# A change to a kernel

A Trainium2 kernel in raw Bass. Each change is traced through the code before it is run; then its result is given, and at the end why.

## The inputs

From the reference program:

~~~python
kernel_name = 'mk_flamingo_gated_d1_seqx_r4_0a0707'
~~~

The reference program's inputs, by name, type and shape:

~~~text
x: float32 [4, 1024, 256]
ctx_768: float32 [4, 154, 192]
mask_BxS2_bk0: bool [4, 154]
g_xattn: float32 [1]
g_ffn: float32 [1]
L0_xattn_W_q: float32 [256, 512]
L0_xattn_W_k: float32 [192, 512]
L0_xattn_W_v: float32 [192, 512]
L0_xattn_W_o: float32 [512, 256]
L0_xattn_b_o: float32 [256]
L0_ffn_gate_w: float32 [32, 256]
L0_ffn_e_bias: float32 [32]
L0_ffn_up_w: float32 [32, 128, 256]
L0_ffn_down_w: float32 [32, 256, 128]
L0_ffn_shared_up_w: float32 [512, 256]
L0_ffn_shared_down_w: float32 [256, 512]
~~~

## The kernel

This version passes the check below. Parts that the changes do not touch are left out, as marked.

~~~python
from contextlib import ExitStack
import concourse.bass as bass
from concourse import mybir
F32 = mybir.dt.float32
BF16 = mybir.dt.bfloat16
I32 = mybir.dt.int32
U32 = mybir.dt.uint32
U8 = mybir.dt.uint8
ALU = mybir.AluOpType
ACT = mybir.ActivationFunctionType
AX_X = mybir.AxisListType.X
P = 128
EPS = 1e-5
BIG = 3.0e38
MASKED = 2.0 ** 100
RSQRT_MAGIC = 1597463007.0
ROUTED_SCALE = 2.5
N_TOK, D = 4096, 256
NB, J = 4, 154
NH, DH, INNER = 8, 64, 512
KC, MC = D // P, INNER // P
NE, NG, GE, TOPG, TOPK = 32, 8, 4, 4, 6
NT = N_TOK // P
TB = 4
NBLK = NT // TB
JP = 160
NCH = NH * JP // P
BANK_H = (3, 2, 3)
BANK_0 = (0, 3, 5)
HALVES = ((0, 4), (1, 5), (2, 6), (3, 7))
REGION = N_TOK + P
N_TILES = 224
N_PAIRS = N_TILES // 2
DUMMY = NE * REGION
KEY_0, V_SIZE = 32, INNER + 2 * P
WIN = KEY_0 + P + DH
V_AT = NT * D
K_AT = V_AT + NB * V_SIZE
PROB_AT = K_AT + MC * NB * J
Q_AT = PROB_AT + NCH * P
ATT_AT = Q_AT + MC * P
TAIL = NE * 512
MAPS = ([("k", 0, m) for m in range(MC)] + [("v", 0, 0), ("v", 0, 1)] + [("k", 1, m) for m in range(MC)]
        + [("v", b, n) for b in range(1, NB) for n in range(2)])
MAP_BANKS = (0, 1, 2, 3, 6, 5, 3, 5, 6, 7, 3, 5, 5, 5, 5, 5)
HEAD_MAPS = 6
MAP_SLOT = {0: (6, 7, 8, 9), 1: (10, 11), 2: (12,), 3: (13,), 4: (14,), 5: (15,)}
HEADS_BANK = (7, 6)
CHUNKS = (1, 2, 3, 6, 7, 8, 0, 4, 5, 9)
LOWER_KEYS = ((0, 1, INNER), (1, 1, INNER + P), (2, 3, 2 * P), (1, 2, 3 * P), (0, 0, 0), (3, 4, P))
UPPER_KEYS = ((2, 2, 2 * P), (1, 1, 3 * P), (2, 3, INNER), (3, 3, INNER + P), (0, 0, 0), (3, 4, P))
C_EYE, C_IOTA, C_BASE, C_TRI, C_CUM, C_TILE, C_EXP, C_SEG, C_PAD, C_DST = 0, 128, 160, 192, 320, 448, 672, 673, 674, 675
C_UP = C_DST + TB * TOPK
WARM = 56
AHEAD, STORE_LAG = 8, 15
R_ID, R_W, R_TO, R_BASE, ROW = D, D + TOPK, D + 2 * TOPK, D + 3 * TOPK, D + 3 * TOPK + 2
GAP, FULL = 5, 3
DVE_NORM = tuple(t for t in range(10, NT) if t % 4 in (2, 3))
ACT_NORM = tuple(t for t in range(10, NT) if t % 4 in (0, 1))
ROW_0 = DUMMY - TOPK * N_TOK
EARLY, EARLY_PAIRS, XT_EARLY = 10, 14, 16
SEG_END = (EARLY, EARLY, 12, 16, 20, 24, 28, 30, 31, NT)
NSEG = len(SEG_END)
NTAB = -(-NSEG // 4)
C_ALL = C_UP + 4 * NTAB
TABLES = [(4 * a, min(4, NSEG - 4 * a) * NE) for a in range(NTAB)]
DONE = [-(-((TOPK * P * t + NE * (P - 1)) // P) // 2) for t in SEG_END[:-1]]
assert (TOPK * P * EARLY - NE * (P - 1)) // P >= 2 * EARLY_PAIRS
PART_READY = {0: DONE[1], EARLY: DONE[2], 12: DONE[3], 16: DONE[4], 20: DONE[5], 24: DONE[6]}
PART_LOAD = {DONE[1] + 5 + 11 * t // 5: t for t in range(24)}
PART_LOAD.update({DONE[6] + 5 + 2 * i: 24 + i for i in range(4)})
STORED = sum(p + STORE_LAG < N_PAIRS for p in PART_LOAD)
N_EARLY, N_LAST = len(PART_LOAD), NT - SEG_END[6]
LATE = [(i, s) for i in range(FULL, NBLK) for s in range(8) if i >= GAP or s >= 4][:-2 * TB]
SHARED_STEP = {10 + 11 * k // 3: task for k, task in enumerate(LATE)}
LAST = NBLK - 1
def flamingo_block(nc, x, x_t, ctx_t, mask, g_xattn, g_ffn, w_q, w_k, w_v, w_o, b_o, gate_t, e_bias,
                   w_sh, w_moe, consts, out):
    x_tiles = x.rearrange("(t p) d -> p t d", p=P)
    out_tiles = out.rearrange("(t p) d -> t p d", p=P)
    rows = nc.dram_tensor("routed_rows", [DUMMY + NE * P + P, ROW], F32, kind="Internal").ap()
    parts = nc.dram_tensor("token_parts", [TOPK * N_TOK + N_TILES * P, D], F32, kind="Internal").ap()
    part_tiles = parts[0:TOPK * N_TOK, :].rearrange("(t p k) d -> t p (k d)", p=P, k=TOPK)
    with ExitStack() as ctx:
        def sb(name, shape, dt):
            return ctx.enter_context(nc.sbuf_tensor(name, shape, dt))
        def sem(name):
            return ctx.enter_context(nc.semaphore(name))
        ps = ctx.enter_context(nc.psum_tensor("ps", [P, 8, 512], F32))
        x_all = sb("x_all", [P, NT, D], F32)
# ... lines 91 to 97 left out
        up_sh = w_shared[:, 0:1024].rearrange("p (c s n) -> p c s n", c=KC, s=4)
# ... lines 99 to 143 left out
        x2t = [a.rearrange("p (c n) -> p c n", c=KC) for a in (
            hid_0[:, 0:1024], hid_0[:, 1024:2048], mid[:, 0:1024], mid[:, 1024:2048], mid[:, 2048:3072],
            mid[:, 12 * ROW:12 * ROW + 1024], mid[:, 12 * ROW + 1024:12 * ROW + 2048], att[:, 2816:3840])]
        sums = big[:, 512:512 + N_LAST * TOPK * D].rearrange("p (r k d) -> p r k d", r=N_LAST, k=TOPK)
        parts_sb = [a.rearrange("p (k d) -> p k d", k=TOPK) for a in (
            big[:, TAIL:TAIL + TOPK * D], big[:, TAIL + TOPK * D:TAIL + 2 * TOPK * D],
            x_n2[:, :, :].rearrange("p t d -> p (t d)")[:, 0:TOPK * D])]
# ... lines 151 to 193 left out
        cum = sb("cum", [P, NTAB], F32)
        excl = sb("excl", [P, NTAB], F32)
        skip = sb("skip", [P, NTAB], F32)
        row_i = sb("row_i", [1, N_TILES], I32)
        exp_i = sb("exp_i", [1, N_TILES], I32)
        end_i = sb("end_i", [1, NE], I32)
        used = x_n1[:, 0, 0:N_TILES + 16]
        need_i = sb("need_i", [1, 8], I32)
        flat = hid[:, :, :, :].rearrange("p a s n -> p (a s n)")
        wk, wv, wq, wo = [flat[:, i * 1024:(i + 1) * 1024].rearrange("p (c n) -> p c n", c=n)
                          for i, n in enumerate((2, 2, KC, MC))]
        ctx_w = mid[:, 0:2 * NB * WIN].rearrange("p (c b w) -> p c b w", c=2, b=NB)
        s_x = [sem(f"x_loaded_{i}") for i in range(4)]
        s_xt = [sem(f"x_t_loaded_{i}") for i in range(4)]
# ... lines 208 to 249 left out
        s_relu = sem("shared_relu")
# ... lines 251 to 254 left out
        s_acc2 = sem("late_shared_added")
# ... lines 256 to 271 left out
        s_need = sem("used_pairs_counted")
# ... lines 273 to 276 left out
        s_xts = sem("rows_t")
        s_ewu = sem("expert_up_weights_copied")
        s_eht = sem("expert_hidden_t")
        s_ey = [sem(f"expert_out_by_{e}") for e in ("act", "dve")]
        s_pick = sem("row_weights_ready")
        s_ys = [sem(f"expert_out_scattered_{i}") for i in range(8)]
        s_pl = [sem(f"parts_loaded_{i}") for i in range(3)]
        s_pl2 = [sem(f"late_parts_loaded_{i}") for i in range(N_LAST)]
        s_fin = sem("tile_finished")
        s_st = sem("output_stored")
        norm_sets = [x_n2[:, 0:TB, :], x_n2[:, TB:2 * TB, :], x_n2b, x_n2c]
        def normed_blk(b):
            return norm_sets[b % 3 if b < NBLK - 1 else 3]
        def normed(t):
            return normed_blk(t // TB)[:, t % TB, :]
        def x2t_bank(b, j):
            return 5 if j == 0 else 4
        def down_bank(t):
            return 4 if t >= NT - TB and t % 2 else 5
        def up_bank(i, s):
            return 4 if i < LAST else s
        def ring_row(p):
            return ring[:, p % AHEAD, :, :] if p % AHEAD < 6 else ring_end[:, p % AHEAD - 6, :, :]
        def xt(p):
            return xt_early[p % 2] if p < XT_EARLY else xt_late[:, p % 2, :]
        block = ctx.enter_context(nc.Block())
        def saved(eng, g):
            return (g + 2) // 2 if eng == 0 else (g + 1) // 2
        @block.sync
        def _(sp):
            def load_x(i):
                sp.dma_start(x_all[:, 8 * i:8 * i + 8, :], x_tiles[:, 8 * i:8 * i + 8, :]).then_inc(s_x[i], 16)
            def load_x_t(i):
                sp.dma_start(xt_in[:, 8 * i:8 * i + 8, :, :], x_t[:, 8 * i:8 * i + 8, :, :]).then_inc(s_xt[i], 16)
            def load_ctx(b):
                for c in range(2):
                    sp.dma_start(ctx_w[:, c, b:b + 2, KEY_0:KEY_0 + J],
                                 ctx_t[:, c, b * J:(b + 2) * J].rearrange("p (b j) -> p b j", b=2)).then_inc(s_ctx[b // 2], 16)
# ... lines 315 to 336 left out
            def pad_ends(q):
                sp.load(regs[q % 4], end_i[0:1, 4 * q:4 * q + 4])
                for j in range(4):
                    at = sp.snap(regs[q % 4][j], min_val=0, max_val=DUMMY)
                    sp.dma_start(rows[bass.ds(at, P), :], pad_row[:]).then_inc(s_zf, 16)
# ... lines 342 to 347 left out
            def load_rows(p):
                if p % 2 == 0:
                    sp.load(regs[p // 2 % 4], row_i[0:1, 2 * p:2 * p + 4])
                if p >= AHEAD:
                    sp.wait_ge(s_rt, p - AHEAD + 1)
                    sp.wait_ge(s_pick, (p - AHEAD) // 2 + 1)
                for j in range(2):
                    at = sp.snap(regs[p // 2 % 4][p % 2 * 2 + j], min_val=0, max_val=DUMMY + NE * P)
                    sp.dma_start(ring_row(p)[:, j, :], rows[bass.ds(at, P), :]).then_inc(s_ld[p % AHEAD], 16)
            def store(t):
                sp.wait_ge(s_fin, t + 1)
                sp.dma_start(out_tiles[t], x_all[:, t, :]).then_inc(s_st, 16)
            for p in range(N_PAIRS):
                if p == 2048 // (2 * ROW):
                    pad_ends(6)
                    sp.wait_ge(s_up, 4 * 5)
                if p == 8:
                    pad_ends(5)
                if p == 11:
                    pad_ends(7)
                if p == EARLY_PAIRS:
                    for i in range(3):
                        sp.wait_ge(s_sca[i], 16 * 24 * len(range(i, NBLK, 3)))
                    sp.wait_ge(s_zf, 16 * (NE + 1))
                load_rows(p)
                if p - STORE_LAG in PART_LOAD:
                    store(PART_LOAD[p - STORE_LAG])
            sp.wait_ge(s_need, 1)
            need = [sp.value_load(need_i[0:1, j:j + 1], min_val=32 * (N_PAIRS - NE // 2) // 8, max_val=32 * N_PAIRS // 8)
                    for j in range(8)]
            for j in range(8):
                sp.wait_ge(s_ys[j], need[j])
            for i in range(N_LAST):
                sp.dma_start(sums[:, i, :, :].rearrange("p k d -> p (k d)"), part_tiles[NT - N_LAST + i]).then_inc(s_pl2[i], 16)
            for u in range(STORED, NT - N_LAST):
                store(u)
            sp.wait_ge(s_st, 16 * NT)
        @block.gpsimd
        def _(pool):
# ... lines 387 to 400 left out
            def add_bias(t):
                pool.wait_ge(s_var, t // 2 + 1)
                nc.gpsimd.tensor_tensor(x_all[:, t, :], x_all[:, t, :], bias_o[:], ALU.add).then_inc(s_xb, 1)
            for t in range(8):
                add_bias(t)
            def normalise(T):
                pool.wait_ge(s_rs, T + 1)
                p3 = prob[T % 3].rearrange("p (h j) -> p h j", h=NH)[:, :, 0:J]
                nc.gpsimd.tensor_tensor(p3, p3, rsum[:, T % 2, :].unsqueeze(2).broadcast_to([P, NH, J]),
                                        ALU.mult).then_inc(s_pn, 1)
            def scatter(i):
                t, k = i // TOPK, i % TOPK
                if t % TB == 0 and k == 0:
                    pool.wait_ge(s_slot, t // TB + 1)
                nc.gpsimd.indirect_dma_start(
                    rows, bass.IndirectOffsetOnAxis(ap=slots[:, t, k:k + 1], axis=0), normed(t), None
                ).then_inc(s_sca[t // TB % 3], 16)
# ... lines 418 to 440 left out
            def two_rows(i):
                scatter(i)
                scatter(i + 1)
            first = (NT + 2 - 11) * TOPK
            two_rows(first)
            pool.wait_ge(s_rk, NBLK - 1)
            two_rows(first + 2)
            pool.wait_ge(s_up, 4)
# ... lines 449 to 459 left out
            two_rows(first + 16)
            pool.wait_ge(s_x2p, NBLK)
            two_rows(first + 18)
            pool.wait_ge(s_lg, NBLK)
            two_rows(first + 20)
            pool.wait_ge(s_lt, NBLK)
            two_rows(first + 22)
            pool.wait_ge(s_up, 11)
# ... lines 468 to 471 left out
            two_rows(first + 28)
            pool.wait_ge(s_rk, NBLK)
            two_rows(first + 30)
            pool.wait_ge(s_dn, 4)
# ... lines 476 to 497 left out
            for p in range(N_PAIRS):
                pool.wait_ge(s_ey[p % 2], p // 2 + 1)
                for j in range(2):
                    nc.gpsimd.indirect_dma_start(
                        parts, bass.IndirectOffsetOnAxis(ap=place[:, p // 2 % 8, p % 2 * 2 + j:p % 2 * 2 + j + 1], axis=0),
                        y_sb[p % 8][:, j * D:(j + 1) * D], None,
                        bounds_check=bound, oob_is_err=False).then_inc(s_ys[p % 8], 16)
        @block.scalar
        def _(act):
            A = nc.scalar
# ... lines 508 to 514 left out
            def save_q(T):
                act.wait_ge(s_hq, T + 1)
                A.activation(q_t[T % 2].rearrange("p m n -> p (m n)"), ps[:, 4, :], ACT.Copy).then_inc(s_q, 1)
            def save_map(g):
                kind, b, n = MAPS[g]
                act.wait_ge(s_mp, g + 1)
                if kind == "k":
                    A.activation(k_all[:, n, 2 * b * J:2 * (b + 1) * J], ps[:, MAP_BANKS[g], 0:2 * J], ACT.Copy,
                                 scale=DH ** -0.5).then_inc(s_ma, 1)
                else:
                    w = 2 * P if n else INNER
                    A.activation(v_all[b][:, INNER * n:INNER * n + w], ps[:, MAP_BANKS[g], 0:w], ACT.Copy).then_inc(s_ma, 1)
# ... lines 527 to 535 left out
            def exps(T, q):
                if q < 2:
                    act.wait_ge(s_max, 2 * T + q + 1)
                if q == 0 and T >= 3:
                    act.wait_ge(s_ptp, 2 * T - 4)
                for i in range(BANK_H[q]):
                    h = BANK_0[q] + i
                    ins = A.activation(prob[T % 3][:, h * JP:h * JP + J], ps[:, q, i * J:(i + 1) * J], ACT.Exp,
                                       bias=nmax[:, T % 2, h:h + 1], scale=rstd1[:, T:T + 1], accum_out=esum[:, T % 2, h:h + 1])
                ins.then_inc(s_exp, 1)
            def normalise(T):
                act.wait_ge(s_rs, T + 1)
                for h in range(NH):
                    p1 = prob[T % 3][:, h * JP:h * JP + J]
                    ins = A.activation(p1, p1, ACT.Copy, scale=rsum[:, T % 2, h:h + 1])
                ins.then_inc(s_pna, 1)
            def save_prob_t(T, g):
                if g <= 1:
                    act.wait_ge(s_ptp, 2 * T + g + 1)
                if g == 0 and T >= 1:
                    act.wait_ge(s_hq, T + 4)
                n = 256 if g == 2 else 512
                A.activation(prob_t[:, 512 * g:512 * g + n], ps[:, (3, 6, 3)[g], 0:n], ACT.Copy).then_inc(s_pt, 1)
            def save_heads(T):
                act.wait_ge(s_hq, T + 5)
                A.activation(att_t.rearrange("p (a n) -> p a n", a=2), ps[:, HEADS_BANK[1]:HEADS_BANK[0] + 1, D:2 * D],
                             ACT.Copy).then_inc(s_at, 1)
            def hidden(i, s):
                act.wait_ge(s_up, 4 * i + s + 1)
                if s == 0 and i >= 2:
                    act.wait_ge(s_dn, 2 * (i - 1))
                h = h_shared[i][:, s, :]
                A.activation(h, ps[:, s, :], ACT.Relu).then_inc(s_relu, 1)
                act.drain()
                A.activation(h, h, ACT.Square).then_inc(s_h, 1)
            def hidden_late(i, s):
                act.wait_ge(s_up, 4 * i + s + 1)
                if s == 0:
                    act.wait_ge(s_dn2, 4 * (i - FULL))
                h = h_late[:, s, :]
                A.activation(h, ps[:, up_bank(i, s), :], ACT.Relu).then_inc(s_relu, 1)
                act.drain()
                A.activation(h, h, ACT.Square).then_inc(s_h, 1)
            def save_x2t(b, j):
                act.wait_ge(s_x2p, b + 1)
                if b == NBLK - 1:
                    act.wait_ge(s_av, NT)
                A.activation(x2t[b][:, :, 256 * j:256 * j + 256].rearrange("p c (t n) -> p c t n", t=2),
                             ps[:, x2t_bank(b, j), :].rearrange("p (t c n) -> p c t n", t=2, c=KC), ACT.Copy).then_inc(s_x2t, 1)
            def logits_exp(b):
                act.wait_ge(s_lg, b + 1)
                if b >= 1:
                    act.wait_ge(s_lt, b)
                A.activation(exp_t[:], ps[:, 5, 0:P], ACT.Exp, scale=-1.0).then_inc(s_le, 1)
# ... lines 590 to 633 left out
            def save_rows_t(p):
                act.wait_ge(s_rt, p + 1)
                if p == 0:
                    act.wait_ge(s_sca[2], 16 * 24 * 2)
                if p == XT_EARLY:
                    act.wait_ge(s_sca[1], 16 * 24 * 3)
                A.activation(xt(p), ps[:, p % 2, :], ACT.Copy).then_inc(s_xts, 1)
            regs = [[act.alloc_register(f"act_exp_{i}_{j}") for j in range(4)] for i in range(2)]
            def copy_up(p):
                if p == 0:
                    act.wait_ge(s_row, 1)
                    for i in range(3):
                        act.wait_ge(s_we[i], 16)
                if p % 2 == 0:
                    act.load(regs[p // 2 % 2], exp_i[0:1, 2 * p:2 * p + 4])
                for j in range(2):
                    e = act.snap(regs[p // 2 % 2][p % 2 * 2 + j], min_val=0, max_val=NE - 1)
                    ins = A.activation(w_up[p % 2][:, j, :], w_exp[:, bass.ds(e, 1), 0:256].rearrange("p a n -> p (a n)"), ACT.Copy)
                ins.then_inc(s_ewu, 1)
            def save_out(p):
                act.wait_ge(s_ed, p + 1)
                act.wait_ge(s_pick, p // 2 + 1)
                if p == 6:
                    act.wait_ge(s_sca[1], 16 * 24 * 2)
                if p >= 8:
                    act.wait_ge(s_ys[p % 8], 32 * (p // 8))
                for j in range(2):
                    ins = A.activation(y_sb[p % 8][:, j * D:(j + 1) * D], ps[:, 6, j * D:(j + 1) * D], ACT.Copy,
                                       scale=pair_w[:, p // 2 % 8, j, 0:1])
                ins.then_inc(s_ey[0], 1)
            def load_parts(t):
                if t in PART_READY:
                    for i in range(8):
                        act.wait_ge(s_ys[i], 32 * -(-(PART_READY[t] - i) // 8))
                if t == 0:
                    act.wait_ge(s_dn2, 4)
                if t >= 3:
                    act.wait_ge(s_fin, t - 2)
                for k in range(0, TOPK, 2):
                    act.dma_start(parts_sb[t % 3][:, k:k + 2, :].rearrange("p k d -> p (k d)"),
                                  part_tiles[t][:, k * D:(k + 2) * D]).then_inc(s_pl[t % 3], 16)
            for p in range(2):
                save_rows_t(p)
                copy_up(p)
            for p in range(N_PAIRS + 2):
                if p + 2 < N_PAIRS:
                    save_rows_t(p + 2)
                    copy_up(p + 2)
                if p >= 2 and p % 2 == 0:
                    save_out(p - 2)
                if p in SHARED_STEP and SHARED_STEP[p][1] < 4:
                    hidden_late(*SHARED_STEP[p])
                if p in PART_LOAD:
                    load_parts(PART_LOAD[p])
            for s in range(4):
                hidden_late(LAST, s)
            for t in range(NT - N_LAST, NT):
                act.wait_ge(s_fin, t + 1)
                act.dma_start(out_tiles[t], x_all[:, t, :]).then_inc(s_st, 16)
        @block.vector
        def _(dve):
            V = nc.vector
            def newton(var, y, a, half, tmp):
                V.tensor_scalar(a, var, EPS, None, ALU.add)
                V.tensor_scalar(half, var, EPS, -0.5, ALU.add, ALU.mult)
                dve.drain()
                V.tensor_scalar(tmp.bitcast(I32), a.bitcast(I32), 1, None, ALU.logical_shift_right)
                dve.drain()
                V.tensor_scalar(y.bitcast(I32), tmp.bitcast(I32), -1.0, RSQRT_MAGIC, ALU.mult, ALU.add)
# ... lines 703 to 710 left out
            def constants():
                dve.wait_ge(s_const, 16 * 6)
                dve.wait_ge(s_tanh, 1)
                dve.wait_ge(s_mrow, 16)
                V.tensor_scalar(mask_bf[:].rearrange("p b j -> p (b j)"), mask_u8, -1.0, MASKED / DH, ALU.add, ALU.mult).then_inc(s_mask, 1)
                V.tensor_copy(tri_bf[:], cst[:, C_TRI:C_TRI + P])
                V.tensor_scalar(bias_o[:], bias_o[:], tanh_g[:, 0:1], None, ALU.mult)
                dve.wait_ge(s_clr, 1)
                V.memset(pad_row[:, R_BASE:R_BASE + 1], 1.0).then_inc(s_ready, 1)
            def stats(t):
                dve.wait_ge(s_x[t // 8], 16)
                for i in range(2):
                    ins = V.bn_stats(st1[:, t % 4 + i, :], x_all[:, t + i, :])
                ins.then_inc(s_var, 1)
                dve.drain()
                for i in range(2):
                    V.bn_aggr(mv1[:, t + i, :], st1[:, t % 4 + i, :])
            def norm_in_scale(a, b):
                dve.drain()
                n = slice(a, b)
                newton(mv1[:, n, 1], rstd1[:, n], nwt[:, 0, n], nwt[:, 1, n], nwt[:, 2, n])
            def save_map(g):
                kind, b, n = MAPS[g]
                dve.wait_ge(s_mp, g + 1)
                if kind == "k":
                    V.tensor_scalar(k_all[:, n, 2 * b * J:2 * (b + 1) * J], ps[:, MAP_BANKS[g], 0:2 * J], DH ** -0.5, None,
                                    ALU.mult).then_inc(s_mv, 1)
                else:
                    w = 2 * P if n else INNER
                    V.tensor_copy(v_all[b][:, INNER * n:INNER * n + w], ps[:, MAP_BANKS[g], 0:w]).then_inc(s_mv, 1)
# ... lines 741 to 751 left out
            def maxima(T, q):
                if q == 0:
                    dve.wait_ge(s_sc, T + 1)
                h, n = BANK_0[q], BANK_H[q]
                V.tensor_reduce(nmax[:, T % 2, h:h + n], ps[:, q, 0:n * J].rearrange("p (a j) -> p a j", a=n),
                                op=ALU.max, axis=AX_X, negate=True)
            def scale_maxima(T, a, b):
                dve.drain()
                V.tensor_scalar(nmax[:, T % 2, a:b], nmax[:, T % 2, a:b], rstd1[:, T:T + 1], None, ALU.mult).then_inc(s_max, 1)
            def invert(T):
                dve.wait_ge(s_exp, 3 * T + 3)
                V.reciprocal(rsum[:, T % 2, :], esum[:, T % 2, :]).then_inc(s_rs, 1)
            def normalise(T):
                p3 = prob[T % 3].rearrange("p (h j) -> p h j", h=NH)[:, :, 0:J]
                V.tensor_tensor(p3, p3, rsum[:, T % 2, :].unsqueeze(2).broadcast_to([P, NH, J]), ALU.mult).then_inc(s_pnv, 1)
            def residual_add(T):
                dve.wait_ge(s_av, T + 1)
                dve.wait_ge(s_xb, T + 1)
                V.tensor_tensor(x_all[:, T, :], ps[:, 7, 0:D], x_all[:, T, :], ALU.add).then_inc(s_x1, 1)
            def residual_stats(T):
                dve.drain()
                V.bn_stats(st2[:], x_all[:, T, :])
                dve.drain()
                V.bn_aggr(mv2[:, T % (2 * TB), :], st2[:])
            def norm_out(b):
# ... lines 777 to 808 left out
                for _ in range(2):
# ... lines 810 to 814 left out
                    dve.drain()
                if 3 <= b < NBLK - 1:
                    dve.wait_ge(s_x2p, b - 2)
                    dve.wait_ge(s_sca[b % 3], 16 * 24 * (b // 3))
                for i in range(TB):
                    T = TB * b + i
                    V.tensor_scalar(normed(T)[:, 0:D], x_all[:, T, :], mv[:, i, 0:1], rstd2[:, i:i + 1],
                                    ALU.subtract, ALU.mult).then_inc(s_xn2, 1)
            def add_shared(i, h):
                dve.wait_ge(s_dn, 2 * i + h + 1)
                x2 = x_all[:, TB * i + 2 * h:TB * i + 2 * h + 2, :].rearrange("p t d -> p (t d)")
                V.scalar_tensor_tensor(x2, ps[:, 6 + h, :], tanh_g[:, 1:2], x2, ALU.mult, ALU.add).then_inc(s_acc, 1)
            def add_late(t, done=None):
                dve.wait_ge(s_dn2, t - TB * FULL + 1)
                V.scalar_tensor_tensor(x_all[:, t, :], ps[:, down_bank(t), t % 2 * D:(t % 2 + 1) * D], tanh_g[:, 1:2], x_all[:, t, :],
                                       ALU.mult, ALU.add).then_inc(done or s_acc2, 1)
            first, other, low, chosen = [grp[:, i, :, :] for i in range(4)]
            def router_scores(b):
                dve.wait_ge(s_lt, b + 1)
                V.tensor_scalar(score[:].rearrange("p t e -> p (t e)"), ps[:, 5, 0:P], 1.0, None, ALU.add)
                dve.drain()
                V.reciprocal(score[:], score[:])
                dve.drain()
                V.tensor_tensor(biased[:], score[:], bias_e[:].unsqueeze(1).broadcast_to([P, TB, NE]), ALU.add)
# ... lines 839 to 926 left out
            for T in range(NT + 3):
# ... lines 928 to 950 left out
                if T % 4 == 2 and T >= 6:
                    norm_out((T - 6) // 4)
                if T % 4 == 0 and T >= 8:
                    router_select((T - 8) // 4)
                if T < NT:
                    invert(T)
                for g in MAP_SLOT.get(T, ()):
                    if g % 2:
                        save_map(g)
                if T == 2:
                    norm_in_scale(4, 16)
                if T == 7:
                    norm_in_scale(16, NT)
                if T % 4 == 3 and T >= 7:
                    router_scores((T - 7) // 4)
            add_shared(0, 0)
            add_shared(0, 1)
            router_scores(7)
# ... lines 969 to 998 left out
            for a, (_, n) in enumerate(TABLES):
                V.scalar_tensor_tensor(inside[0:n, a, 0:N_TILES], cst[0:n, C_TILE:C_TILE + N_TILES], cum[0:n, a:a + 1],
                                       inside[0:n, a, 0:N_TILES], ALU.is_lt, ALU.mult).then_inc(s_pst, 1)
            dve.wait_ge(s_tab, 1)
            V.tensor_tensor(tile_key[:], tile_key[:], ps[:, 5, 0:N_TILES], ALU.add)
            V.tensor_copy(exp_i[:], ps[0:1, 5, 256:256 + N_TILES])
            dve.drain()
            V.tensor_scalar(row_i[:], tile_key[0:1, :], -1.0, None, ALU.add).then_inc(s_row, 1)
            V.tensor_scalar(used[0:1, 0:N_TILES], tile_key[0:1, :], DUMMY + 0.5, None, ALU.is_lt)
            V.tensor_scalar(used[0:1, N_TILES:N_TILES + 8], iota_e[0:1, 0:8], -2.0, 15.0, ALU.mult, ALU.add)
            dve.drain()
            V.tensor_reduce(used[0:1, N_TILES + 8:N_TILES + 9], used[0:1, 0:N_TILES], op=ALU.add, axis=AX_X)
            dve.drain()
            V.tensor_scalar(need_i[:], used[0:1, N_TILES:N_TILES + 8], used[0:1, N_TILES + 8:N_TILES + 9], None, ALU.add)
            dve.drain()
            V.tensor_scalar(need_i[:], need_i[:], 4, None, ALU.logical_shift_right)
            dve.drain()
            V.tensor_scalar(need_i[:], need_i[:], 32.0, None, ALU.mult).then_inc(s_need, 1)
            add_shared(2, 0)
            add_shared(2, 1)
            def pick_rows(q):
                for p in (2 * q, 2 * q + 1):
                    dve.wait_ge(s_ld[p % AHEAD], 32 * (p // AHEAD + 1))
                    if q >= 8:
                        dve.wait_ge(s_ys[p % 8], 32 * (p // 8 - 1))
                at = 2 * q % AHEAD
                r = (ring[:, at:at + 2, :, :] if at < 6 else ring_end).rearrange("p a j d -> p (a j) d")
# ... lines 1026 to 1035 left out
            def relu_square(p):
                dve.wait_ge(s_eu, p + 1)
                h, r = ps[:, 2 + p % 2, 0:256], relu[p % 2]
                V.tensor_scalar(r, h, 0.0, None, ALU.max)
                dve.drain()
                V.scalar_tensor_tensor(h_t[p % 3], h, 0.0, r, ALU.max, ALU.mult).then_inc(s_eht, 1)
            def save_out(p):
                dve.wait_ge(s_ed, p + 1)
                if p == 7:
                    dve.wait_ge(s_sca[2], 16 * 24 * 2)
                if p >= 8:
                    dve.wait_ge(s_ys[p % 8], 32 * (p // 8))
                w = pair_w[:, p // 2 % 8, 2:4, 0]
                V.tensor_tensor(y_sb[p % 8].rearrange("p (j d) -> p j d", j=2),
                                ps[:, 7, :].rearrange("p (j d) -> p j d", j=2),
                                w.unsqueeze(2).broadcast_to([P, 2, D]), ALU.mult).then_inc(s_ey[1], 1)
            def add_parts(t, step):
                g = parts_sb[t % 3]
                if step == 0:
                    dve.wait_ge(s_pl[t % 3], 48 * (t // 3 + 1))
                    V.tensor_tensor(g[:, 0:3, :], g[:, 0:3, :], g[:, 3:6, :], ALU.add)
                elif step == 1:
                    V.tensor_tensor(g[:, 0, :], g[:, 0, :], g[:, 1, :], ALU.add)
                    V.tensor_tensor(x_all[:, t, :], x_all[:, t, :], g[:, 2, :], ALU.add)
                else:
                    V.tensor_tensor(x_all[:, t, :], x_all[:, t, :], g[:, 0, :], ALU.add).then_inc(s_fin, 1)
            for p in range(N_PAIRS + 2):
                if p < N_PAIRS:
# ... lines 1064 to 1070 left out
                for step in (2, 1, 0):
                    if p - 3 - step in PART_LOAD:
                        add_parts(PART_LOAD[p - 3 - step], step)
                        dve.drain()
            for p, t in PART_LOAD.items():
                for step in range(3):
                    if p + 3 + step > N_PAIRS + 1:
                        add_parts(t, step)
                        dve.drain()
            for i in range(N_LAST):
                t = NT - N_LAST + i
                g = sums[:, i, :, :]
                dve.wait_ge(s_pl2[i], 16)
                V.tensor_tensor(g[:, 0:3, :], g[:, 0:3, :], g[:, 3:6, :], ALU.add)
                dve.drain()
                V.tensor_tensor(g[:, 0, :], g[:, 0, :], g[:, 1, :], ALU.add)
                V.tensor_tensor(x_all[:, t, :], x_all[:, t, :], g[:, 2, :], ALU.add)
                dve.drain()
                V.tensor_tensor(x_all[:, t, :], x_all[:, t, :], g[:, 0, :], ALU.add)
                dve.drain()
            for t in range(NT - N_LAST, NT):
                add_late(t, s_fin)
        @block.tensor
        def _(pe):
            M = nc.tensor.matmul
            pe.wait_ge(s_ones, 1)
            for i in range(WARM):
                M(ps[:, 4, 0:P], ones_bf[:], ones_bf[:], start=True, stop=True)
            pe.wait_ge(s_clr, 1)
            pe.wait_ge(s_wk, 16)
            def queries(T):
                if T % 8 == 0:
                    pe.wait_ge(s_xt[T // 8], 16)
                if T >= 1:
                    pe.wait_ge(s_q, T)
                if T >= 9 and T % TB == 1:
                    pe.wait_ge(s_x2t, 2 * ((T - 9) // TB) + 2)
                for m in range(MC):
                    for c in range(KC):
                        ins = M(ps[:, 4, m * P:(m + 1) * P], wq[:, c, m * P:(m + 1) * P], xt_in[:, T, c, :],
                                start=c == 0, stop=c == KC - 1, skip_group_check=True)
                return ins
            def two_heads(h, c):
                return wv[:, c, :].rearrange("p (g n) -> p g n", g=2)[:, :, h * DH:(h + 1) * DH]
            def map_half(b, bank, half, h, key, at, c):
                return M(ps[half * DH:(half + 1) * DH, bank, at:at + P], ctx_w[:, c, b, KEY_0 + key:KEY_0 + key + DH], two_heads(h, c),
                         start=c == 0, stop=c == 1, skip_group_check=True)
            def values_map(b, bank):
                for h, key, at in ((0, 0, 0), (3, KEY_0, P)):
                    for c in range(2):
                        M(ps[:, bank, at:at + P], ctx_w[:, c, b, KEY_0 + key:KEY_0 + key + P], two_heads(h, c), start=c == 0,
                          stop=c == 1, skip_group_check=True)
                for h, low, high, at in ((2, DH, 0, 2 * P), (1, KEY_0 + DH, KEY_0, 3 * P)):
                    for c in range(2):
                        map_half(b, bank, 0, h, low, at, c)
                        ins = map_half(b, bank, 1, h, high, at, c)
                return ins
            def ends_map(b, bank):
                for h, key, at in ((0, P, 0), (1, -KEY_0, P)):
                    for c in range(2):
                        map_half(b, bank, 0, h, key, at, c)
                        ins = map_half(b, bank, 1, h + 2, key, at, c)
                return ins
# ... lines 1134 to 1164 left out
            def bank_free(T, q):
                if T >= 1:
                    pe.wait_ge(s_exp, 3 * T - 2 + q)
            def mask_row(b, q):
                r = slice(0, DH) if q == 0 else slice(DH, 2 * DH)
                return M(ps[:, q, 0:BANK_H[q] * J].rearrange("p (h j) -> p h j", j=J), ones_bf[r, :],
                         mask_bf[r, b:b + 1, :].broadcast_to([DH, BANK_H[q], J]), start=True, stop=False,
                         skip_group_check=True)
            def head(T, m, half):
                b = T // (NT // NB)
                h = HALVES[m][half]
                q = 0 if h < BANK_0[1] else 1 if h < BANK_0[2] else 2
                r = slice(half * DH, (half + 1) * DH)
                at = (h - BANK_0[q]) * J
                return M(ps[:, q, at:at + J], q_t[T % 2][r, m, :], k_all[r, m, b * J:(b + 1) * J], start=False, stop=True,
                         skip_group_check=True)
# ... lines 1181 to 1214 left out
            def head_piece(T, q, rows, piece, start, stop=False):
                h, c, at = piece
                n, at = CHUNKS.index(5 * q + c) * P, at + q * DH
                return M(ps[h % 2 * DH:(h % 2 + 1) * DH, HEADS_BANK[q], D + h // 2 * P:D + (h // 2 + 1) * P],
                         v_all[T // (NT // NB)][rows, at:at + DH], prob_t[rows, n:n + P], start=start, stop=stop, skip_group_check=True)
            def heads_out(T):
# ... lines 1221 to 1224 left out
                for i in range(0, 6, 2):
                    head_piece(T, 0, lower, LOWER_KEYS[i], i == 0)
                    head_piece(T, 0, lower, LOWER_KEYS[i + 1], i == 0)
                    if i != 2:
                        pe.wait_ge(s_pt, 3 * T + (2 if i == 0 else 3))
                    head_piece(T, 1, upper, UPPER_KEYS[i], i == 0)
                    ins = head_piece(T, 1, upper, UPPER_KEYS[i + 1], i == 0)
# ... lines 1232 to 1239 left out
            def attn_out(T):
                pe.wait_ge(s_at, T + 1)
                if T == 0:
                    pe.wait_ge(s_wos, 1)
                for m in range(MC):
                    ins = M(ps[:, 7, 0:D], att_t[:, (m + 2) % MC * P:((m + 2) % MC + 1) * P], wo[:, m, :], start=m == 0, stop=m == MC - 1,
                            skip_group_check=True)
                ins.then_inc(s_av, 1)
            def normed_2_t(b, j):
# ... lines 1249 to 1253 left out
                for i in range(2):
                    T = TB * b + 2 * j + i
# ... lines 1256 to 1260 left out
            def logits(b):
                pe.wait_ge(s_x2t, 2 * b + 2)
                for c in range(KC):
                    for i in range(TB):
                        ins = M(ps[i * NE:(i + 1) * NE, 5, 0:P], gate_w[:, c, :], x2t[b][:, c, i * P:(i + 1) * P],
                                start=c == 0, stop=c == KC - 1, skip_group_check=True)
                ins.then_inc(s_lg, 1)
            def logits_t(b):
                pe.wait_ge(s_le, b + 1)
                nc.tensor.transpose(ps[:, 5, 0:P], exp_t[:], ident).then_inc(s_lt, 1)
            def ranks(b):
                pe.wait_ge(s_sel, b + 1)
                if b >= 1:
                    pe.wait_ge(s_slot, b)
                o = ps[:, 5, 0:P].rearrange("p (t e) -> p t e", t=TB)
                M(o, tri_bf[:], sel[:], start=True, stop=False, skip_group_check=True)
                M(o, ones_bf[:], live.unsqueeze(1).broadcast_to([P, TB, NE]), start=False, stop=False, skip_group_check=True)
                for i in range(TB - 1):
                    ins = M(o[:, i + 1:TB, :], ones_bf[:], sel[:, i:i + 1, :].broadcast_to([P, TB - 1 - i, NE]),
                            start=False, stop=i == TB - 2, skip_group_check=True)
                ins.then_inc(s_rk, 1)
            def up(i, s):
# ... lines 1283 to 1289 left out
                if i >= 1:
                    pe.wait_ge(s_relu, 4 * i + s - 3)
                for c in range(KC):
                    ins = M(ps[:, s, :], up_sh[:, c, s, :], x2t[i][:, c, :], start=c == 0, stop=c == KC - 1)
                ins.then_inc(s_up, 1)
            def down(i, h):
                if h == 0:
                    pe.wait_ge(s_h, 4 * i + 4)
                if i == 0:
                    pe.wait_ge((s_at, s_x1)[h], NT)
                else:
                    pe.wait_ge(s_acc, 2 * i - 1 + h)
                for t in (2 * h, 2 * h + 1):
                    for s in range(4):
                        ins = M(ps[:, 6 + h, t % 2 * D:(t % 2 + 1) * D], h_shared[i][:, s, t * P:(t + 1) * P], down_sh[:, s, :],
                                start=s == 0, stop=s == 3, skip_group_check=True)
                ins.then_inc(s_dn, 1)
            def up_late(i, s):
                if s == 0:
                    pe.wait_ge(s_x2t, 2 * i + 2)
                if i < LAST:
                    pe.wait_ge(s_relu, 4 * i + s)
                for c in range(KC):
                    ins = M(ps[:, up_bank(i, s), :], up_sh[:, c, s, :], x2t[i][:, c, :], start=c == 0, stop=c == KC - 1)
                ins.then_inc(s_up, 1)
            def down_late(t):
                if t % TB == 0:
                    pe.wait_ge(s_h, t + TB)
                if t > NT - TB + 1:
                    pe.wait_ge(s_fin, t - 1)
                elif TB * FULL < t <= NT - TB:
                    pe.wait_ge(s_acc2, t - TB * FULL)
                h = h_odd if t // TB == FULL else h_late
                for s in range(4):
                    ins = M(ps[:, down_bank(t), t % 2 * D:(t % 2 + 1) * D], h[:, s, t % TB * P:(t % TB + 1) * P], down_sh[:, s, :],
                            start=s == 0, stop=s == 3, skip_group_check=True)
                ins.then_inc(s_dn2, 1)
            for T in range(NT + 3):
                if T < NT:
                    scores(T)
                elif T == NT + 1:
                    for s in range(3):
                        up(0, s)
# ... lines 1333 to 1378 left out
            down(2, 0)
            pe.wait_ge(s_slot, NBLK)
            for a, (s, n) in enumerate(TABLES):
                for i in range(2):
# ... lines 1383 to 1413 left out
            def rows_t(p):
                pe.wait_ge(s_ld[p % AHEAD], 32 * (p // AHEAD + 1))
                if p == 0:
                    pe.wait_ge(s_relu, 4 * GAP)
                for j in range(2):
                    for c in range(KC):
                        ins = nc.tensor.transpose(ps[:, p % 2, j * 256 + c * P:j * 256 + (c + 1) * P],
                                                  ring_row(p)[:, j, c * P:(c + 1) * P], ident)
                return ins
            def expert(p, j):
                return pe.snap(regs[p // 2 % 2][p % 2 * 2 + j], min_val=0, max_val=NE - 1)
            def expert_up(p):
                pe.wait_ge(s_xts, p + 1)
                pe.wait_ge(s_ewu, p + 1)
                if p >= 2:
                    pe.wait_ge(s_eht, p - 1)
                for j in range(2):
                    for c in range(KC):
                        ins = M(ps[:, 2 + p % 2, j * P:(j + 1) * P], w_up[p % 2][:, j, c * P:(c + 1) * P],
                                xt(p)[:, j * 256 + c * P:j * 256 + (c + 1) * P],
                                start=c == 0, stop=c == KC - 1, skip_group_check=True)
                return ins
            def expert_down(p):
                if p % 2 == 0:
                    pe.load(regs[p // 2 % 2], exp_i[0:1, 2 * p:2 * p + 4])
                pe.wait_ge(s_eht, p + 1)
                if p < 2:
                    pe.wait_ge(s_acc, 2 * FULL - 1 + p)
                else:
                    pe.wait_ge(s_ey[p % 2], p // 2)
# ... lines 1444 to 1451 left out
            for p in range(N_PAIRS + 2):
                if p < N_PAIRS:
                    expert_up(p).then_inc(s_eu, 1)
                if p + 2 < N_PAIRS:
                    rows_t(p + 2).then_inc(s_rt, 1)
                if p >= 2:
                    expert_down(p - 2).then_inc(s_ed, 1)
                if p in SHARED_STEP:
                    i, s = SHARED_STEP[p]
                    if s < 4:
                        up_late(i, s)
                    else:
                        down_late(TB * i + s - 4)
            for s in range(4):
                if s in (0, 2):
                    pe.wait_ge((s_xts, s_eht)[s // 2], N_PAIRS)
                up_late(LAST, s)
            for t in range(NT - TB, NT):
                down_late(t)
_INS = ["x", "x_t", "ctx_t", "mask", "g_xattn", "g_ffn", "w_q", "w_k", "w_v", "w_o", "b_o", "gate_t", "e_bias",
        "w_sh", "w_moe", "consts"]
def kernel(x, ctx_768, mask_BxS2_bk0, g_xattn, g_ffn, L0_xattn_W_q, L0_xattn_W_k, L0_xattn_W_v, L0_xattn_W_o,
           L0_xattn_b_o, L0_ffn_gate_w, L0_ffn_e_bias, L0_ffn_up_w, L0_ffn_down_w, L0_ffn_shared_up_w,
# ... lines 1475 to 1481 left out
    def by_rows(a, chunks):
        a = np.asarray(a, f32)
        full = np.zeros((chunks * P, a.shape[1]), f32)
        full[:a.shape[0]] = a
        return full.reshape(chunks, P, -1).transpose(1, 0, 2)
    def by_halves(a):
        a = np.asarray(a, f32)
        return a.reshape(a.shape[0], NH, DH)[:, [h for pair in HALVES for h in pair], :].reshape(a.shape[0], -1)
# ... lines 1490 to 1524 left out
    for name in _INS:
        a = np.ascontiguousarray(arrays[name])
        feeds[f"in_{name}"] = a
        args.append(nc.dram_tensor(f"in_{name}", a.shape, mybir.dt.from_np(a.dtype), kind="ExternalInput").ap())
    out = nc.dram_tensor("out", arrays["x"].shape, F32, kind="ExternalOutput").ap()
# ... lines 1530 to 1533 left out
~~~

## The check

Each version is built for the chip and then run in the instruction-level simulator with its race detector on. The run must end, and the outputs must be finite and agree with the reference within bounds. A version can fail by a data race, a semaphore race, a deadlock, NaN or inf, wrong values, a read of memory that it has not written, or a refusal by the build. The simulator fills memory that was never written with NaN and refuses most reads of bytes that still belong to an earlier tile. The race detector takes semaphore waits and drains, with what follows from them, as order. Queue order serves between TensorE's matmuls and transposes, except in the row-tile case below; on another engine it does not order a compute instruction's write after an earlier compute instruction's read, whatever the distance. It also counts as data races, when nothing orders them, two engines on one PSUM bank and 32-partition quadrant, reads included; two matmuls from different row tiles of one tiling mode into one bank and quadrant; and two Pool instructions in which different Q7 cores both read or both write the same 16 partitions, the cores being counted from each operand's start partition. A wait on an engine's compute instruction covers its earlier compute instructions. Most reads of SBUF or PSUM bytes last written under another tensor's name are refused, padding included.

## Change 1, to the kernel above

~~~diff
--- before.py
+++ after.py
@@ -59,19 +59,19 @@
 ACT_NORM = tuple(t for t in range(10, NT) if t % 4 in (0, 1))
 ROW_0 = DUMMY - TOPK * N_TOK
 EARLY, EARLY_PAIRS, XT_EARLY = 10, 14, 16
-SEG_END = (EARLY, EARLY, 12, 16, 20, 24, 28, 30, 31, NT)
+SEG_END = (EARLY, EARLY, 12, 16, 20, 24, 26, 28, 30, NT)
 NSEG = len(SEG_END)
 NTAB = -(-NSEG // 4)
 C_ALL = C_UP + 4 * NTAB
 TABLES = [(4 * a, min(4, NSEG - 4 * a) * NE) for a in range(NTAB)]
 DONE = [-(-((TOPK * P * t + NE * (P - 1)) // P) // 2) for t in SEG_END[:-1]]
 assert (TOPK * P * EARLY - NE * (P - 1)) // P >= 2 * EARLY_PAIRS
-PART_READY = {0: DONE[1], EARLY: DONE[2], 12: DONE[3], 16: DONE[4], 20: DONE[5], 24: DONE[6]}
+PART_READY = {0: DONE[1], EARLY: DONE[2], 12: DONE[3], 16: DONE[4], 20: DONE[5]}
 PART_LOAD = {DONE[1] + 5 + 11 * t // 5: t for t in range(24)}
-PART_LOAD.update({DONE[6] + 5 + 2 * i: 24 + i for i in range(4)})
+PART_LOAD.update({103 + 2 * i: 24 + i for i in range(4)})
 STORED = sum(p + STORE_LAG < N_PAIRS for p in PART_LOAD)
-N_EARLY, N_LAST = len(PART_LOAD), NT - SEG_END[6]
-LATE = [(i, s) for i in range(FULL, NBLK) for s in range(8) if i >= GAP or s >= 4][:-2 * TB]
+N_LAST = NT - SEG_END[7]
+LATE = [(i, s) for i in range(FULL, NBLK) for s in range(8) if i >= GAP or s >= 4][:-TB]
 SHARED_STEP = {10 + 11 * k // 3: task for k, task in enumerate(LATE)}
 LAST = NBLK - 1
 def flamingo_block(nc, x, x_t, ctx_t, mask, g_xattn, g_ffn, w_q, w_k, w_v, w_o, b_o, gate_t, e_bias,
@@ -198,7 +198,7 @@
         exp_i = sb("exp_i", [1, N_TILES], I32)
         end_i = sb("end_i", [1, NE], I32)
         used = x_n1[:, 0, 0:N_TILES + 16]
-        need_i = sb("need_i", [1, 8], I32)
+        need_i = sb("need_i", [1, 16], I32)
         flat = hid[:, :, :, :].rearrange("p a s n -> p (a s n)")
         wk, wv, wq, wo = [flat[:, i * 1024:(i + 1) * 1024].rearrange("p (c n) -> p c n", c=n)
                           for i, n in enumerate((2, 2, KC, MC))]
@@ -292,9 +292,7 @@
         def x2t_bank(b, j):
             return 5 if j == 0 else 4
         def down_bank(t):
-            return 4 if t >= NT - TB and t % 2 else 5
-        def up_bank(i, s):
-            return 4 if i < LAST else s
+            return 5 if t < NT - TB else (0, 1, 4, 5)[t % 4]
         def ring_row(p):
             return ring[:, p % AHEAD, :, :] if p % AHEAD < 6 else ring_end[:, p % AHEAD - 6, :, :]
         def xt(p):
@@ -357,6 +355,16 @@
             def store(t):
                 sp.wait_ge(s_fin, t + 1)
                 sp.dma_start(out_tiles[t], x_all[:, t, :]).then_inc(s_st, 16)
+            def load_counts(which):
+                low, high = ((NT * TOPK, N_PAIRS), (SEG_END[7] * TOPK, DONE[7]))[which]
+                sp.wait_ge(s_need, 1)
+                return [sp.value_load(need_i[0:1, 8 * which + j:8 * which + j + 1], min_val=32 * ((low + 15 - 2 * j) // 16),
+                                      max_val=32 * ((2 * high + 15 - 2 * j) // 16)) for j in range(8)]
+            def load_parts(t):
+                sp.wait_ge(s_fin, t - 2)
+                for k in range(0, TOPK, 2):
+                    sp.dma_start(parts_sb[t % 3][:, k:k + 2, :].rearrange("p k d -> p (k d)"),
+                                 part_tiles[t][:, k * D:(k + 2) * D]).then_inc(s_pl[t % 3], 16)
             for p in range(N_PAIRS):
                 if p == 2048 // (2 * ROW):
                     pad_ends(6)
@@ -370,11 +378,16 @@
                         sp.wait_ge(s_sca[i], 16 * 24 * len(range(i, NBLK, 3)))
                     sp.wait_ge(s_zf, 16 * (NE + 1))
                 load_rows(p)
+                if p == 106:
+                    need = load_counts(1)
+                    for j in range(8):
+                        sp.wait_ge(s_ys[j], need[j])
+                    for t in range(SEG_END[5], SEG_END[5] + 3):
+                        load_parts(t)
                 if p - STORE_LAG in PART_LOAD:
                     store(PART_LOAD[p - STORE_LAG])
-            sp.wait_ge(s_need, 1)
-            need = [sp.value_load(need_i[0:1, j:j + 1], min_val=32 * (N_PAIRS - NE // 2) // 8, max_val=32 * N_PAIRS // 8)
-                    for j in range(8)]
+            load_parts(SEG_END[5] + 3)
+            need = load_counts(0)
             for j in range(8):
                 sp.wait_ge(s_ys[j], need[j])
             for i in range(N_LAST):
@@ -573,7 +586,7 @@
                 if s == 0:
                     act.wait_ge(s_dn2, 4 * (i - FULL))
                 h = h_late[:, s, :]
-                A.activation(h, ps[:, up_bank(i, s), :], ACT.Relu).then_inc(s_relu, 1)
+                A.activation(h, ps[:, 4, :], ACT.Relu).then_inc(s_relu, 1)
                 act.drain()
                 A.activation(h, h, ACT.Square).then_inc(s_h, 1)
             def save_x2t(b, j):
@@ -683,10 +696,8 @@
                     save_out(p - 2)
                 if p in SHARED_STEP and SHARED_STEP[p][1] < 4:
                     hidden_late(*SHARED_STEP[p])
-                if p in PART_LOAD:
+                if p in PART_LOAD and PART_LOAD[p] < SEG_END[5]:
                     load_parts(PART_LOAD[p])
-            for s in range(4):
-                hidden_late(LAST, s)
             for t in range(NT - N_LAST, NT):
                 act.wait_ge(s_fin, t + 1)
                 act.dma_start(out_tiles[t], x_all[:, t, :]).then_inc(s_st, 16)
@@ -824,10 +835,10 @@
                 dve.wait_ge(s_dn, 2 * i + h + 1)
                 x2 = x_all[:, TB * i + 2 * h:TB * i + 2 * h + 2, :].rearrange("p t d -> p (t d)")
                 V.scalar_tensor_tensor(x2, ps[:, 6 + h, :], tanh_g[:, 1:2], x2, ALU.mult, ALU.add).then_inc(s_acc, 1)
-            def add_late(t, done=None):
+            def add_late(t):
                 dve.wait_ge(s_dn2, t - TB * FULL + 1)
                 V.scalar_tensor_tensor(x_all[:, t, :], ps[:, down_bank(t), t % 2 * D:(t % 2 + 1) * D], tanh_g[:, 1:2], x_all[:, t, :],
-                                       ALU.mult, ALU.add).then_inc(done or s_acc2, 1)
+                                       ALU.mult, ALU.add).then_inc(s_acc2, 1)
             first, other, low, chosen = [grp[:, i, :, :] for i in range(4)]
             def router_scores(b):
                 dve.wait_ge(s_lt, b + 1)
@@ -959,7 +970,7 @@
                         save_map(g)
                 if T == 2:
                     norm_in_scale(4, 16)
-                if T == 7:
+                if T == 11:
                     norm_in_scale(16, NT)
                 if T % 4 == 3 and T >= 7:
                     router_scores((T - 7) // 4)
@@ -1008,8 +1019,9 @@
             V.tensor_scalar(used[0:1, N_TILES:N_TILES + 8], iota_e[0:1, 0:8], -2.0, 15.0, ALU.mult, ALU.add)
             dve.drain()
             V.tensor_reduce(used[0:1, N_TILES + 8:N_TILES + 9], used[0:1, 0:N_TILES], op=ALU.add, axis=AX_X)
+            V.tensor_scalar(need_i[0:1, 8:16], used[0:1, N_TILES:N_TILES + 8], excl[0:1, 2:3], None, ALU.add)
             dve.drain()
-            V.tensor_scalar(need_i[:], used[0:1, N_TILES:N_TILES + 8], used[0:1, N_TILES + 8:N_TILES + 9], None, ALU.add)
+            V.tensor_scalar(need_i[0:1, 0:8], used[0:1, N_TILES:N_TILES + 8], used[0:1, N_TILES + 8:N_TILES + 9], None, ALU.add)
             dve.drain()
             V.tensor_scalar(need_i[:], need_i[:], 4, None, ALU.logical_shift_right)
             dve.drain()
@@ -1080,16 +1092,14 @@
             for i in range(N_LAST):
                 t = NT - N_LAST + i
                 g = sums[:, i, :, :]
+                add_late(t)
                 dve.wait_ge(s_pl2[i], 16)
                 V.tensor_tensor(g[:, 0:3, :], g[:, 0:3, :], g[:, 3:6, :], ALU.add)
                 dve.drain()
                 V.tensor_tensor(g[:, 0, :], g[:, 0, :], g[:, 1, :], ALU.add)
                 V.tensor_tensor(x_all[:, t, :], x_all[:, t, :], g[:, 2, :], ALU.add)
                 dve.drain()
-                V.tensor_tensor(x_all[:, t, :], x_all[:, t, :], g[:, 0, :], ALU.add)
-                dve.drain()
-            for t in range(NT - N_LAST, NT):
-                add_late(t, s_fin)
+                V.tensor_tensor(x_all[:, t, :], x_all[:, t, :], g[:, 0, :], ALU.add).then_inc(s_fin, 1)
         @block.tensor
         def _(pe):
             M = nc.tensor.matmul
@@ -1307,17 +1317,14 @@
             def up_late(i, s):
                 if s == 0:
                     pe.wait_ge(s_x2t, 2 * i + 2)
-                if i < LAST:
-                    pe.wait_ge(s_relu, 4 * i + s)
+                pe.wait_ge(s_relu, 4 * i + s)
                 for c in range(KC):
-                    ins = M(ps[:, up_bank(i, s), :], up_sh[:, c, s, :], x2t[i][:, c, :], start=c == 0, stop=c == KC - 1)
+                    ins = M(ps[:, 4, :], up_sh[:, c, s, :], x2t[i][:, c, :], start=c == 0, stop=c == KC - 1)
                 ins.then_inc(s_up, 1)
             def down_late(t):
                 if t % TB == 0:
                     pe.wait_ge(s_h, t + TB)
-                if t > NT - TB + 1:
-                    pe.wait_ge(s_fin, t - 1)
-                elif TB * FULL < t <= NT - TB:
+                if TB * FULL < t <= NT - TB:
                     pe.wait_ge(s_acc2, t - TB * FULL)
                 h = h_odd if t // TB == FULL else h_late
                 for s in range(4):
@@ -1462,10 +1469,7 @@
                         up_late(i, s)
                     else:
                         down_late(TB * i + s - 4)
-            for s in range(4):
-                if s in (0, 2):
-                    pe.wait_ge((s_xts, s_eht)[s // 2], N_PAIRS)
-                up_late(LAST, s)
+            pe.wait_ge(s_xts, N_PAIRS)
             for t in range(NT - TB, NT):
                 down_late(t)
 _INS = ["x", "x_t", "ctx_t", "mask", "g_xattn", "g_ffn", "w_q", "w_k", "w_v", "w_o", "b_o", "gate_t", "e_bias",
~~~

### Trace

1. Hunks in order.
- Constants: SEG_END[6:9] becomes 26, 28, 30; PART_READY loses 24; tiles 24..27 get PART_LOAD keys 103, 105, 107, 109; N_LAST uses SEG_END[7]; LATE keeps four more tasks.
- need_i grows to [1, 16].
- up_bank goes; down_bank gives banks 0, 1, 4, 5 for tiles 28..31.
- SP gains load_counts and load_parts. A block at p == 106 waits on s_ys and loads tiles 24, 25, 26; tile 27 loads after the loop.
- ACT: hidden_late reads bank 4 only; load_parts is limited to t < 24; the last four hidden_late calls go.
- DVE: add_late always increments s_acc2; norm_in_scale(16, NT) moves from T == 7 to T == 11; need_i[8:16] is formed from excl; the last loop does add_late first and ends with s_fin.
- PE: up_late always waits on s_relu and uses bank 4; down_late loses its s_fin wait; the tail waits for s_xts at 112.

2. Constants by hand. DONE is ceil(floor((768t + 4064)/128)/2): t=10 gives 46, then 52 (12), 64 (16), 76 (20), 88 (24), 94 (26), 100 (28), 106 (30). PART_LOAD starts at 51 + 11t//5: tile 0 at 51, 21 at 97, 22 at 99, 23 at 101. N_LAST stays 4 and NTAB stays 3.

3. LATE has 32 tasks less 4 = 28. Tasks 24..27 are (7, 0..3), at p = 98, 101, 105, 109. Is bank 4 free for each? `pe.wait_ge(s_relu, 4 * i + s)` asks for 28..31, so each previous Relu has read the bank. Is h_late free? ACT waits s_dn2 >= 16 at s == 0, which covers down_late(27), issued at p = 94. Both close.

4. PE tail. down_late(28) waits s_h >= 32, which covers the last read of bank 4, and s_acc2 >= 16, which covers add_late(27) on bank 5. s_xts >= 112 covers ACT's last reads of banks 0 and 1. Tiles 29..31 each have their own bank, so DVE reading bank 0 does not meet PE writing bank 1. The Trainium skill's PSUM page asks for separation by bank and quadrant, and that holds.

5. DVE tail. add_late(t) writes x_all[:, t, :]; a drain stands before the next access to it, and another before the final add with s_fin. s_fin totals 28 + 4 = 32, as ACT's stores ask. The waits dropped from down_late guarded banks that are now distinct.

6. Counts. Row 0 of need_i: 32*((u + 15 - 2j) >> 4), with u from 192 to 224, gives 384..448, inside the bounds. Row 1 uses excl[0, 2]. Table 2 begins at segment 8, so an exclusive tile count there would be the tiles of tokens below tile 28, 168 to 200, matching low and 2*high. The lines that write excl are left out. The new tensor_scalar reads used[224:232], written before the earlier drain, and the reduce beside it writes only used[232]. No clash.

7. norm_in_scale(16, NT) at T == 11: rstd1 of tile 16 is first read on the printed lines by exps/scale_maxima for T = 16. Part of the pipeline around it (scores, slot_step, the DVE loop head) is left out; the printed reads leave room.

8. The SP block at p == 106. It follows load_rows(106) and precedes load_rows(107). Can the s_ys waits be met? They need at most pairs 0..99. Pair 99's down matmul is at PE iteration 101, which asks for rows up to rows_t(103). Loads up to 106 are issued. These waits can be met.

9. Inside it, load_parts(t) waits `s_fin, t - 2`. Tile 24 needs s_fin >= 22: tile 21, key 97, has step 2 at DVE iteration 97 + 5 = 102. Tile 25 needs 23: tile 22, key 99, at iteration 104. Tile 26 needs 24: tile 23, key 101, step 2 at iteration 106. How far can the others run while SP stands here?

10. PE iteration 105: expert_up(105) raises s_eu to 106, then `rows_t(p + 2)` is rows_t(107). It waits s_ld[3] >= 32*(13 + 1) = 448. Pairs 3..99 of that slot give only 416; the last 32 come from load_rows(107), which SP has not issued. PE therefore stops in iteration 105 and never issues expert_up(106).

11. DVE iteration 106: does tile 23's step 2 come before anything that needs PE? The step loop is printed after the `if p < N_PAIRS:` body, which is left out. relu_square waits `s_eu, p + 1`. For pair 106 that is 107, unreachable by step 10. The guard on 112 pairs inside a loop of 114 trips fits relu_square(p) in that body. pick_rows(53), if at iteration 106, would wait for s_ld of pair 107 too, the same missing load. Either call blocks DVE before step 2 of tile 23.

12. Could another placement save it? A relu_square delayed by one or two trips would have to lie outside the guard, and expert_up(p) asks only s_eht >= p - 1, so such a delay cannot be excluded from PE's printed waits alone. The guard still has to hold some per-pair work, and relu_square(p) or pick_rows at index p is the plain fit. The steps cannot run earlier: `p - 3 - step in PART_LOAD` fixes tile 23's at 106.

13. The cycle: SP waits for s_fin = 24 before load_rows(107); DVE needs s_eu = 107 before giving it; PE needs load_rows(107) before expert_up(106). In the version before, SP had no parts load in its row loop, and ACT waited for s_fin while row loads went on. For tile 25 (s_fin 23, iteration 104) the chain would not close, since DVE at 104 needs only expert_up(104).

14. Weighing. Banks, tail order and s_fin totals close. The excl value rests partly on unseen lines. The cycle at p = 106 depends on counts, not timing, so it would occur on every schedule, given relu_square(p) in DVE's guarded body. The expected first failure is a hang with SP at load_parts(26).

Verdict before the run: it deadlocks (chance of passing: 11 in 100).

### Result

The version deadlocked.

~~~text
DeadlockException: Deadlock detected!
simulate(): machine quiescent with 14 timeline(s) still parked — deadlock:
  Core 0: SP waits for DVE, DVE waits for PE, PE waits for SP.
  Core 0: SP is stuck at I-2198 (DMACopy, kernel.py:366): tile_finished (Sem210) is 23 and must be >= 24. DVE I-10399 (TensorTensor, kernel.py:1073) would add 1, but comes 18 instructions after I-10378, where DVE is stuck; 8 more instructions would add to it.
  Core 0: DVE is stuck at I-10378 (EventSemaphore, just before kernel.py:1061): expert_down_psum (Sem188) is 103 and must be >= 104. PE I-17310 (Matmult, kernel.py:1453) would add 1, but comes 8 instructions after I-17283, where PE is stuck; 8 more instructions would add to it.
  Core 0: PE is stuck at I-17283 (Matmult, kernel.py:1427): rows_loaded_3 (Sem181) is 416 and must be >= 448. SP I-2209 (DMACopy, kernel.py:354) would add 16, but comes 5 instructions after I-2198, where SP is stuck; 1 more instruction would add to it.
  Core 0: PL is stuck at I-3551
~~~

## Trying a fix

Steps 10 and 13 found it: SP at load_parts(26), tile_finished 23 of 24; PE at rows_t(107), rows_loaded_3 416 of 448. DVE's observed wait is expert_down_psum 103 of 104, from expert_down(103) behind rows_t(107). Load tile 26 after all row loads, beside tile 27.

~~~diff
--- before.py
+++ after.py
@@ -383,9 +383,10 @@
                     for j in range(8):
                         sp.wait_ge(s_ys[j], need[j])
-                    for t in range(SEG_END[5], SEG_END[5] + 3):
+                    for t in range(SEG_END[5], SEG_END[5] + 2):
                         load_parts(t)
                 if p - STORE_LAG in PART_LOAD:
                     store(PART_LOAD[p - STORE_LAG])
-            load_parts(SEG_END[5] + 3)
+            for t in range(SEG_END[5] + 2, SEG_END[5] + 4):
+                load_parts(t)
             need = load_counts(0)
             for j in range(8):
~~~

load_rows(111) asks for s_rt 104 and s_pick 52, and the last store in the row loop for s_fin 21, so SP issues every row load before waiting for s_fin 24. DVE needs tile 26's parts only at iteration 110. Slot reuse and the s_pl totals stay. A race at the tail or a wrong excl count, whose producer is left out, could have been hidden by the hang; the printed order makes a pass likely. Chance of passing: 84 in 100.

The patched version passed the check.

The run confirms that both DVE and SP get past the stuck point, and that no race shows in the tail; the patched version was not run on a chip. The patch cures the cycle: tiles 24 and 25 still load at `p == 106`, and only tile 26 gives up its place before the row loads of pairs 107 to 111. A later `p` inside the loop might also serve, but how early is safe rests on left-out lines. The `excl` count was not tested alone.

## Why change 1 failed

The deciding rule is in the code and the message: an engine stopped at a semaphore wait does not issue its later instructions, so a queue that feeds the pipeline may wait only for progress that its earlier loads can give. Before the change ACT issued the parts loads with their `s_fin` waits, while SP went on with row loads; SP's `store` waits asked only for tiles whose keys lie 15 iterations back. The cycle depends on counts, not timing, so a chip would hang too (not run).

The trace in hindsight. Steps 9, 10 and 13 decided it, and the run bore out their SP and PE waits. One link is not the reported one. Step 13 says "DVE needs s_eu = 107 before giving it", which rests on left-out lines; DVE stood at the wait of save_out(103) on `s_ed`. Step 11 guessed at relu_square or pick_rows as the blocker and overlooked that PE iteration 105 issues expert_down(103) after rows_t(107). Step 6's `excl` value and step 7's placement also rested on left-out lines; both edits remain in the patched version, so the check accepts them there.

To carry over. When a wait on a consumer's progress is moved into the loop of the queue that feeds the pipeline, count how many iterations ahead each engine must be fed to give that progress, including the issue order inside each engine's iteration.
